# A change to a kernel

A Trainium2 kernel in raw Bass for eight cores. Each change is traced through the code before it is run; then its result is given, and at the end why.

## The inputs

From the reference program:

~~~python
kernel_name = 'mk_prb_d1_jaxref_1024_4d715f'
def setup_inputs(seed: int = 0):
    np.random.seed(seed)
    _w = jnp.asarray
    def _L0_attn_setup():
        import jax, jax.numpy as jnp
        import numpy as np
        NUM_HEADS = 16
        EPS = 1e-05
        key = jax.random.key(seed)
        ks = jax.random.split(key, 9)
        B, S, D = (2, 2048, 1024)
        s = 1.0 / np.sqrt(D)
        return {'x': jax.random.normal(ks[0], (B, S, D), dtype=jnp.float32), 'Wq': jax.random.uniform(ks[1], (D, D), jnp.float32, -s, s), 'bq': jax.random.uniform(ks[2], (D,), jnp.float32, -s, s), 'Wk': jax.random.uniform(ks[3], (D, D), jnp.float32, -s, s), 'bk': jax.random.uniform(ks[4], (D,), jnp.float32, -s, s), 'Wv': jax.random.uniform(ks[5], (D, D), jnp.float32, -s, s), 'bv': jax.random.uniform(ks[6], (D,), jnp.float32, -s, s), 'Wo': jax.random.uniform(ks[7], (D, D), jnp.float32, -s, s), 'bo': jax.random.uniform(ks[8], (D,), jnp.float32, -s, s)}
    _L0_attn_in = _L0_attn_setup()
    def _L0_ffn_setup():
        import jax, jax.numpy as jnp
        import numpy as np
        LN_EPS = 1e-12
        key = jax.random.key(seed)
        ks = jax.random.split(key, 8)
        B, S, H, I, E = (4, 2048, 1024, 4096, 8)
        sH = 1.0 / np.sqrt(H)
        sI = 1.0 / np.sqrt(I)
        return {'hidden_states': jax.random.normal(ks[0], (B, S, H), dtype=jnp.float32), 'Wr': jax.random.uniform(ks[1], (E, H), jnp.float32, -sH, sH), 'W1': jax.random.uniform(ks[2], (E, H, I), jnp.float32, -sH, sH), 'b1': jax.random.uniform(ks[3], (E, I), jnp.float32, -sH, sH), 'Wo': jax.random.uniform(ks[4], (I, H), jnp.float32, -sI, sI), 'bo': jax.random.uniform(ks[5], (H,), jnp.float32, -sI, sI), 'gamma': jnp.ones((H,), jnp.float32), 'beta': jnp.zeros((H,), jnp.float32)}
    _L0_ffn_in = _L0_ffn_setup()
    _d = {
        "L0_attn_x": _L0_attn_in["x"],
        "L0_attn_Wq": _L0_attn_in["Wq"],
        "L0_attn_bq": _L0_attn_in["bq"],
        "L0_attn_Wk": _L0_attn_in["Wk"],
        "L0_attn_bk": _L0_attn_in["bk"],
        "L0_attn_Wv": _L0_attn_in["Wv"],
        "L0_attn_bv": _L0_attn_in["bv"],
        "L0_attn_Wo": _L0_attn_in["Wo"],
        "L0_attn_bo": _L0_attn_in["bo"],
        "L0_ffn_Wr": _L0_ffn_in["Wr"],
        "L0_ffn_W1": _L0_ffn_in["W1"],
        "L0_ffn_b1": _L0_ffn_in["b1"],
        "L0_ffn_Wo": _L0_ffn_in["Wo"],
        "L0_ffn_bo": _L0_ffn_in["bo"],
        "L0_ffn_gamma": _L0_ffn_in["gamma"],
        "L0_ffn_beta": _L0_ffn_in["beta"],
    }
    _x0 = _d["L0_attn_x"]
    _d["L0_attn_x"] = jax.random.normal(jax.random.fold_in(jax.random.key(seed), 1), (4, 4096, 1024), dtype=_x0.dtype)
    del _x0
    return _d
~~~

## The kernel

This version passes the check below. Parts that the changes do not touch are left out, as marked.

~~~python
import numpy as np
import ml_dtypes
from contextlib import ExitStack
import concourse.bass as bass
import concourse.mybir as mybir
from concourse.bass_utils import run_bass_kernel_spmd
F32 = mybir.dt.float32
BF16 = mybir.dt.bfloat16
I32 = mybir.dt.int32
AF = mybir.ActivationFunctionType
ALU = mybir.AluOpType
AX = mybir.AxisListType.X
BF = ml_dtypes.bfloat16
D = 1024
S = 4096
T = 2048
NE = 8
NP = 8
CAPS = [296, 288, 284, 272, 264, 260, 256, 256]
BASE = [sum(CAPS[:r]) for r in range(NE + 1)]
NSLOT = BASE[NE]
NBLK = NSLOT // 128
NPASS = 8
XA = [(0, 296, 584)[r % 3] for r in range(NE)]
XR = 868
HR = 768
EPS1 = 1e-5
EPS3 = 1e-12
def groups_first():
    out = []
    for k in range(3):
        out.append([("Q", k), ("K", k), ("K", 4 + k), ("V", k), ("NQ", k), ("NK", k),
                    ("V", 4 + k), ("NK", 4 + k)])
    out.append([("Q", 3), ("K", 3), ("K", 7), ("NQ", 3), ("NK", 3), ("NK", 7), ("V", 3), ("V", 7)])
    return out
def groups_fill(g):
    out = [("Q", i) for i in range(4)] + [("K", i) for i in range(8)]
    out += [("V", 0), ("V", 1)] + [("NQ", i) for i in range(4)] + [("V", 2), ("V", 3)]
    out += [("NK", i) for i in range(4)] + [("V", 4), ("V", 5)]
    out += [("NK", i) for i in range(4, 8)] + [("V", 6), ("V", 7)]
    if g == 1:
        out.append(("RT", 0))
    return out
def n_units(kind):
    return 8 if kind in ("Q", "K", "V") else 1
def base_of(g):
    return 32 * g + (1 if g >= 2 else 0)
def index_of(g):
    seq = [x for blk in groups_first() for x in blk] if g == 0 else groups_fill(g)
    return {key: base_of(g) + i for i, key in enumerate(seq)}
def n_parts(kind):
    return {"V": 4, "RT": 2}.get(kind, 1)
def n_steps(kind):
    return {"Q": 8, "K": 8, "V": 2}.get(kind, 1)
def fill_plan(g):
    seq = groups_fill(g + 1)
    runs = []
    for i in range(0, len(seq), 2):
        two = tuple(seq[i:i + 2])
        kind = two[0][0]
        for part in range(n_parts(kind)):
            for phase in range(2):
                runs += [(two, part, phase, u) for u in range(n_steps(kind))]
        runs.append(None)
    def spread(rate):
        plan, at, credit = [[] for _ in range(128)], 0, 0.0
        for n in range(124):
            credit = min(credit + rate, 3.0)
            if at < len(runs) and runs[at] is None:
                at += 1
                continue
            while at < len(runs) and runs[at] and credit >= 1 and len(plan[n]) < 2:
                if plan[n] and plan[n][-1][:3] != runs[at][:3]:
                    break
                plan[n].append(runs[at])
                at += 1
                credit -= 1
        return plan, at >= len(runs) - 1
    rate = 1.0
    while not spread(rate)[1]:
        rate += 0.01
    return spread(rate)[0]
def build():
    nc = bass.Bass("TRN2", target_bir_lowering=False)
    x_h = nc.dram_tensor("xseq", [S, D], F32, kind="ExternalInput").ap()
    wq_h = nc.dram_tensor("wq_c", [NP, 128, 1024], F32, kind="ExternalInput").ap()
    wk_h = nc.dram_tensor("wk_c", [NP, 128, 1024], F32, kind="ExternalInput").ap()
    wv_h = nc.dram_tensor("wv_c", [NP, 128, 1024], F32, kind="ExternalInput").ap()
    wo_h = nc.dram_tensor("wo_c", [128, 8 * 1024], F32, kind="ExternalInput").ap()
    sm_h = nc.dram_tensor("small_c", [128, 24], F32, kind="ExternalInput").ap()
    b1_h = nc.dram_tensor("b1_c", [NE * 128, 32], F32, kind="ExternalInput").ap()
    wr_h = nc.dram_tensor("wr_c", [128, 256], F32, kind="ExternalInput").ap()
    w1_h = nc.dram_tensor("w1_c", [NE * 16, 128, 2048], F32, kind="ExternalInput").ap()
    wo2_h = nc.dram_tensor("wo2_c", [16, 128, 2048], F32, kind="ExternalInput").ap()
    bo_h = nc.dram_tensor("bo_b", [128, D], F32, kind="ExternalInput").ap()
    bo2_h = nc.dram_tensor("bo2_b", [128, D], F32, kind="ExternalInput").ap()
    ga_h = nc.dram_tensor("ga_b", [128, D], F32, kind="ExternalInput").ap()
    be_h = nc.dram_tensor("be_b", [128, D], F32, kind="ExternalInput").ap()
    y_h = nc.dram_tensor("y", [T, D], F32, kind="ExternalOutput").ap()
    xn_scr = nc.dram_tensor("xn_scr", [T, D], BF16, kind="Internal").ap()
    res_scr = nc.dram_tensor("res_scr", [T, D], F32, kind="Internal").ap()
    w1bf = nc.dram_tensor("w1bf", [NE * 16 * 128, 2048], BF16, kind="Internal").ap()
    wo2bf = nc.dram_tensor("wo2bf", [16, 128, 2048], BF16, kind="Internal").ap()
# ... lines 104 to 121 left out
    with ctx:
        E = ctx.enter_context
        def sb(stack, name, cols, dt):
            return stack.enter_context(nc.sbuf_tensor(name, [128, cols], dt))
# ... lines 126 to 137 left out
        def part(cols):
            used[0] += cols
            return tiny[:, used[0] - cols:used[0]]
# ... lines 141 to 171 left out
        xnT = sb(st_x, "xnT", 8 * S, BF16)
# ... lines 173 to 175 left out
        O_u = sb(st_a, "O_u", 16 * 1024, BF16)
# ... lines 177 to 196 left out
        E(nc.sbuf_tensor("ow_region", [128, 24 * 1024], BF16))
        st_w = ExitStack()
# ... lines 199 to 202 left out
        sums = sb(st_w, "sums", 512, F32)
# ... lines 204 to 225 left out
        ctok = sb(st_w, "ctok", 16, F32)
        st_w.close()
        st_w = ExitStack()
        sb(st_w, "upto_rec", 2048, F32)
        oneR = sb(st_w, "oneR", 2048, BF16)
        oneB = sb(st_w, "oneB", 16 * 3 * NBLK, BF16)
        lsum = sb(st_w, "lsum", 3 * NBLK, F32)
# ... lines 233 to 236 left out
        st_b = ExitStack()
        KT = [None, None]
        QT = [None, None]
        V = [None, None]
        KT[0] = sb(st_b, "KT0", S, BF16)
        QT[0] = sb(st_b, "QT0", T, BF16)
        V[0] = sb(st_b, "V0", 32 * 192, BF16)
        wqkv = [sb(st_b, f"wqkv{j}", 3072, BF16) for j in range(2)]
        sqq = sb(st_b, "sqq", 2048, BF16)
        st_c = ExitStack()
        KT[1] = sb(st_c, "KT1", S, BF16)
        QT[1] = sb(st_c, "QT1", T, BF16)
        V[1] = sb(st_c, "V1", 32 * 192, BF16)
        P = [sb(st_c, f"P{j}", 1024, BF16) for j in range(6)]
        st_c.close()
        st_c = ExitStack()
# ... lines 253 to 255 left out
        st_c.close()
        st_b.close()
        st_b = ExitStack()
        rt = [None] * 16
        for j in range(7, 16):
            rt[j] = sb(st_b, f"rt{j}", D, F32)
        bos = sb(st_b, "bos", D, F32)
# ... lines 263 to 265 left out
        st_b = ExitStack()
# ... lines 267 to 271 left out
        def ps(stack, name, cols, dt):
            return stack.enter_context(nc.psum_tensor(name, [128, cols], dt))
# ... lines 274 to 277 left out
        fb = [ps(pa, f"fb{j}", 512, F32) for j in range(2)]
# ... lines 279 to 289 left out
        def sem(name):
            return E(nc.semaphore(name))
# ... lines 292 to 295 left out
        s_ms = sem("s_ms")
# ... lines 297 to 304 left out
        s_xo = sem("s_xo")
        s_xp = sem("s_xp")
        s_rp = sem("s_rp")
        s_rc = sem("s_rc")
        s_rt = sem("s_rt")
        s_nr = sem("s_nr")
        s_xns = [sem(f"s_xns{j}") for j in range(2)]
        s_w = [sem(f"s_w{j}") for j in range(2)]
        s_F = sem("s_F")
        s_E = sem("s_E")
        s_E0 = sem("s_E0")
# ... lines 316 to 327 left out
        s_dst = sem("s_dst")
# ... lines 329 to 371 left out
        idx = [index_of(g) for g in range(NP)]
        plans = [fill_plan(g) for g in range(NP - 1)]
        n_groups = base_of(NP)
        pos_last = {g: max(idx[g].values()) for g in range(NP)}
        out_ve, out_se, n_ve, n_se = {}, {}, 0, 0
        for g in range(NP):
            for key, f in sorted(idx[g].items(), key=lambda kv: kv[1]):
# ... lines 379 to 392 left out
        def squares_upto(g, key):
            kind, i = key
            if g == 0:
                return 3 * (i % 4) + (1 if kind == "NQ" else 2 if i < 4 else 3)
            return 12 + 3 * (g - 1) + (1 if kind == "NQ" else 2 if i < 4 else 3)
        def square_slot(g, key):
            kind, i = key
            if g == 0:
                return 0 if kind == "NQ" else 1 if i < 4 else 2
            return i % 4
        def blocks_of_step(e):
            return list(range(BASE[e - 1] // 128, BASE[e] // 128)) if e >= 1 else []
        def loads_of_step(e):
            if e + 1 >= NE:
                return []
            return list(range(-(-BASE[e + 1] // 128), -(-BASE[e + 2] // 128)))
        def experts_upto(b):
            return next(e for e in range(1, NE + 1) if BASE[e] >= 128 * (b + 1))
# ... lines 411 to 428 left out
        def pool_order():
            at = pe_times()
            todo = [(at["Z", 2 * (k - 8) + 1], ("W", k)) for k in range(8, NE * 16)]
            todo += [(at["T", b - 3] + 1.0, ("XE", b)) for b in range(3, NBLK)]
            todo += [(at["Y", b - 3] + 7.0 if b >= 3 else at["Y", 0] - 12.0 - 8.0 * (2 - b), ("X", b))
                     for b in range(NBLK)]
            todo += [(at["Y", b] + 11.0, ("SC", b)) for b in range(NBLK)]
            todo += [(at["Y", b - 2] + 11.1 if b >= 2 else at["Y", 0] - 27.0 + 8.0 * b, ("RES", b))
                     for b in range(NBLK)]
            return [what for _, what in sorted(todo, key=lambda x: x[0])]
        block = E(nc.Block())
        def meet(eng):
            eng.sem_inc(b_in, 1)
            eng.wait_ge(b_go, 1)
            eng.sem_inc(b_out, 1)
        @block.sync
        def _(sy):
            for i in range(32):
                row = (i // 2) * 128 + (T if i % 2 else 0)
                if i >= 6:
                    sy.wait_ge(s_np if i % 2 else s_nm, i // 2 - 2)
                sy.dma_start(out=xt[i % 6][:, :], in_=x_h[row:row + 128, :]).then_inc(s_xl[i % 6], 16)
            sy.wait_ge(s_to, 16)
            sy.dma_start(out=iota, in_=iota_c[:, :]).then_inc(s_io, 16)
            sy.wait_ge(s_F, n_groups)
            sy.dma_start(out=bos[:, :], in_=bo_h[:, :]).then_inc(s_bos, 16)
            sy.wait_ge(s_wo2c, 16 * 16)
            for c in range(16):
                sy.wait_ge(s_P, 128 * (NP - 1) + 6 * c + 1)
                sy.dma_start(out=wo2[:, c * 2048:(c + 1) * 2048], in_=wo2bf[c]).then_inc(s_wo2, 16)
            for tt in range(16):
                sy.wait_ge(s_oa, tt + 1)
                grp = 0 if tt < 5 else 1 if tt < 12 else 2
                sy.dma_start(out=res_scr[tt * 128:(tt + 1) * 128, :], in_=rt[tt][:, :]).then_inc(s_rs[grp], 16)
                if tt == 8:
                    sy.wait_ge(s_rs[0], 16 * 5)
                    sy.dma_start(out=bo2s[:, :], in_=bo2_h[:, :]).then_inc(s_gb, 16)
            sy.wait_ge(s_op, 16)
            sy.dma_start(out=gas[:, :], in_=ga_h[:, :]).then_inc(s_gb, 16)
            sy.dma_start(out=bes[:, :], in_=be_h[:, :]).then_inc(s_gb, 16)
        def gp_gather_xe(ge, b):
            if b >= 3:
                ge.wait_ge(f_T, b - 2)
            ge.indirect_dma_start(
                out=xe[b % 3][:, :], out_offset=None, in_=xn_scr[:, :],
                in_offset=bass.IndirectOffsetOnAxis(idxg[:, b:b + 1], 0)).then_inc(f_g[b % 3], 16)
        def gp_gather_x(ge, b):
            if b >= 2:
                ge.wait_ge(f_xa, b - 1)
            ge.indirect_dma_start(
                out=xg[b % 2][:, :], out_offset=None, in_=x_h[0:T, :],
                in_offset=bass.IndirectOffsetOnAxis(idxg[:, b:b + 1], 0)).then_inc(f_xg[b % 2], 16)
        def gp_gather_res(ge, b):
            if b >= 2:
                ge.wait_ge(f_o, b - 1)
            ge.indirect_dma_start(
                out=rb[b % 2][:, :], out_offset=None, in_=res_scr[:, :],
                in_offset=bass.IndirectOffsetOnAxis(idxg[:, b:b + 1], 0)).then_inc(f_rb[b % 2], 16)
        def gp_scatter(ge, b):
            ge.wait_ge(f_o, b + 1)
            ge.indirect_dma_start(
                out=y_h[:, :], out_offset=bass.IndirectOffsetOnAxis(idxs[:, b:b + 1], 0),
                in_=xb[b % 3][:, :], in_offset=None,
                bounds_check=T - 1, oob_is_err=False).then_inc(f_sc[b % 3], 16)
        def gp_weights(ge, k):
            if k >= 8:
                ge.wait_ge(f_Z, 2 * (k - 8) + 2)
            ge.indirect_dma_start(
                out=w1r[k % 8][:, :], out_offset=None, in_=w1bf[:, :],
                in_offset=bass.IndirectOffsetOnAxis(widx[:, k:k + 1], 0)).then_inc(f_w[k % 8], 16)
# ... lines 499 to 512 left out
                    gp_gather_res(ge, i)
        @block.gpsimd
        def _(ge):
            def load_w(g):
                ge.dma_start(out=wqkv[g % 2][:, 0:1024], in_=wq_h[g]).then_inc(s_w[g % 2], 16)
                ge.dma_start(out=wqkv[g % 2][:, 1024:2048], in_=wk_h[g]).then_inc(s_w[g % 2], 16)
                ge.dma_start(out=wqkv[g % 2][:, 2048:3072], in_=wv_h[g]).then_inc(s_w[g % 2], 16)
            load_w(0)
            ge.memset(V[0][:, :].rearrange("p (c s) -> p c s", s=192)[:, :, 64:128], 1.0).then_inc(s_ms, 1)
            ge.memset(ones[:, :], 1.0).then_inc(s_ms, 1)
            ge.memset(smask[:, :], 1.0).then_inc(s_ms, 1)
            ge.wait_ge(s_ms, 3)
# ... lines 525 to 531 left out
                                 scalar2=nmp[j][:, 1:2], op0=ALU.mult, op1=ALU.add).then_inc(s_np, 1)
                ge.wait_ge(s_nm, t + 1)
                ge.dma_start(out=xn_scr[t * 128:(t + 1) * 128, :], in_=xnf[j][:, :]).then_inc(s_xns[j], 16)
            load_w(1)
            ge.wait_ge(s_np, 16)
            ge.memset(V[1][:, :].rearrange("p (c s) -> p c s", s=192)[:, :, 64:128], 1.0).then_inc(s_ms, 1)
            def cast_w1(k):
                if k >= 4:
                    ge.wait_ge(s_w1c[k % 4], 16 * (k // 4))
                ge.dma_start(out=w1bf[k * 128:(k + 1) * 128, :], in_=w1_h[k]).then_inc(s_w1c[k % 4], 16)
            for g in range(NP):
                if g + 2 < NP:
                    ge.wait_ge(s_F, pos_last[g] + 1)
                    load_w(g + 2)
                for c in range(18):
                    ge.wait_ge(s_P, 128 * g + 7 * c + 1)
                    i = 18 * g + c
                    if i < 96 and i % 6 == 5:
                        ge.dma_start(out=wo2bf[i // 6], in_=wo2_h[i // 6]).then_inc(s_wo2c, 16)
                    else:
# ... lines 552 to 599 left out
        def te_block_in(te, b):
            te.wait_ge(f_g[b % 3], 16 * (b // 3 + 1))
            if b >= 2:
                te.wait_ge(f_X, b - 1)
            for kc in range(8):
                ins = te.transpose(xp[b % 2][:, kc * 128:(kc + 1) * 128],
                                   xe[b % 3][:, kc * 128:(kc + 1) * 128], idb[:, :])
            ins.then_inc(f_T, 1)
# ... lines 608 to 660 left out
        def _(te):
            def unit(key, u):
                kind, i = key
                f = idx[0][key]
                bank = fb[f % 2]
                w = wqkv[0]
                if u == 0 and f >= 2:
                    if f - 2 in out_ve:
                        te.wait_ge(s_E, out_ve[f - 2])
                    else:
                        te.wait_ge(s_E0, out_se[f - 2])
                if kind in ("Q", "K"):
                    off = 0 if kind == "Q" else 1024
                    ins = te.matmul(bank[:, :], w[:, off + u * 128:off + (u + 1) * 128],
                                    xnT[:, u * S + i * 512:u * S + (i + 1) * 512],
                                    start=(u == 0), stop=(u == 7))
                elif kind == "V":
                    j = u // 2
                    for kc in range((u % 2) * 4, (u % 2) * 4 + 4):
                        tok = (4 * i + j) * 128
                        ins = te.matmul(bank[:, j * 128:(j + 1) * 128],
                                        xnT[:, kc * S + tok:kc * S + tok + 128],
                                        w[:, 2048 + kc * 128:2048 + (kc + 1) * 128],
                                        start=(kc == 0), stop=(kc == 7))
                else:
                    te.wait_ge(s_sqr, squares_upto(0, key))
# ... lines 687 to 689 left out
                if u == n_units(kind) - 1:
                    ins.then_inc(s_F, 1)
            halves = [0]
            def step(g, two, part, phase, u):
                kind = two[0][0]
                last = u == n_steps(kind) - 1
                w = wqkv[g % 2]
                if u == 0:
                    if phase == 0 and part == 0:
                        te.wait_ge(s_E, out_ve[idx[g][two[0]] - 1])
                        if kind in ("NQ", "NK"):
                            te.wait_ge(s_sqr, squares_upto(g, two[-1]))
                        if kind == "RT":
                            te.wait_ge(s_oh, 1)
                    elif phase == 1:
                        te.wait_ge(s_H, halves[0])
                for k in range(u * 4, u * 4 + 4) if kind == "V" else range(1):
                    for b, (_, i) in enumerate(two):
                        r0 = 64 * ((b + phase + part) % 2)
                        r1 = r0 + 64
                        if kind in ("Q", "K"):
                            off = (0 if kind == "Q" else 1024) + u * 128
                            ins = te.matmul(fb[b][:, :], w[r0:r1, off:off + 128],
                                            xnT[r0:r1, u * S + i * 512:u * S + (i + 1) * 512],
                                            start=(phase == 0 and u == 0), stop=(phase == 1 and last))
                        elif kind == "V":
                            tok = (4 * i + part) * 128
                            ins = te.matmul(fb[b][:, part * 128:(part + 1) * 128],
                                            xnT[r0:r1, k * S + tok:k * S + tok + 128],
                                            w[r0:r1, 2048 + k * 128:2048 + (k + 1) * 128],
                                            start=(phase == 0 and k == 0), stop=(phase == 1 and k == 7))
                        elif kind == "RT":
                            m = ones if part else up
                            ins = te.matmul(fb[b][:, part * 128:(part + 1) * 128], m[r0:r1, :], oh[r0:r1, :],
                                            start=(phase == 0), stop=(phase == 1))
                        else:
                            sl = square_slot(g, (kind, i))
                            ins = te.matmul(fb[b][:, :], bones[r0:r1, :], sqq[r0:r1, sl * 512:(sl + 1) * 512],
                                            start=(phase == 0), stop=(phase == 1))
                        if last and phase == 1 and part == n_parts(kind) - 1 and (kind != "V" or k == 7):
                            ins.then_inc(s_F, 1)
                if last and phase == 0:
                    ins.then_inc(s_H, 1)
                    halves[0] += 1
# ... lines 734 to 751 left out
            def project(key):
                for u in range(n_units(key[0])):
                    unit(key, u)
            for i in range(19):
                todo = []
                if i >= 7:
                    k, j = divmod(i - 7, 4)
                    todo = first[k][2 * j:2 * j + 2]
                    if j == 0:
                        te.wait_ge(s_w[0], 48)
                        te.wait_ge(s_xo, 4 * k + 4)
                        te.wait_ge(s_xp, 4 * k + 4)
                t = i - 1
# ... lines 765 to 792 left out
            def copied(f):
                if f > seen[0]:
                    if f in out_ve:
                        te.wait_ge(s_E, out_ve[f])
                    else:
                        te.wait_ge(s_E0, out_se[f])
                    seen[0] = f
# ... lines 800 to 812 left out
            def values(n, rows, h, x):
                c = n % 32
                lo = rows * 64
                first = rows == 0 if h == x else rows == 1
                return te.matmul(acc[h][:, :],
                                 V[(n // 128) % 2][lo:lo + 64, c * 192 + h * 64:c * 192 + h * 64 + 128],
                                 P[n % 6][lo:lo + 64, h * 512:(h + 1) * 512],
                                 start=(c == 0 and first), stop=(c == 31 and not first))
            def lists(k):
                if k == 0:
                    te.wait_ge(s_li, 1)
                    te.wait_ge(s_E, n_ve)
                for tt in range(4 * k, 4 * k + 4):
                    for h in range(2):
                        ins = te.matmul(fb[h][:, 0:3 * NBLK],
                                        oneR[h * 64:h * 64 + 64, tt * 128:(tt + 1) * 128],
                                        oneB[h * 64:h * 64 + 64, tt * 3 * NBLK:(tt + 1) * 3 * NBLK],
                                        start=(tt == 0), stop=(tt == 15))
                if k == 3:
                    ins.then_inc(s_lp, 1)
# ... lines 833 to 838 left out
            for p in range(513):
                n = 2 * p
                a = n - 2
                g, r = divmod(n, 128)
                x = (p + 1) % 2
                plan = [plans[g][r], plans[g][r + 1]] if g < NP - 1 else [[], []]
                if r == 0 and g < NP - 1:
                    te.wait_ge(s_w[(g + 1) % 2], 48 * ((g + 1) // 2 + 1))
                fresh = a >= 0 and a % 32 == 0 and a > 0
                if n + 2 < 1024:
                    te.wait_ge(s_P, n + 1)
# ... lines 850 to 857 left out
                    te.wait_ge(s_cp, a // 32)
                if a >= 0:
                    te.wait_ge(s_P, a + 2)
                    copied(idx[a // 128][("V", (a % 32) // 4)])
                    if a == 0:
                        te.wait_ge(s_lg, 1)
                    values(a, 0, x, x)
# ... lines 865 to 1020 left out
            def o_apply(tt):
                se.wait_ge(s_or, tt + 1)
                se.activation(out=rt[tt][:, :], in_=rt[tt][:, :], func=AF.Identity,
                              bias=nmr[tt % 2][:, :], scale=rs[tt % 2][:, :]).then_inc(s_oa, 1)
# ... lines 1025 to 1056 left out
        def ve_lists(ve, link, total, tok, out):
            link(ve.scalar_tensor_tensor(out=tok[:, :], in0=total[:, 2 * NBLK:3 * NBLK], scalar=128.0,
                                         in1=total[:, NBLK:2 * NBLK], op0=ALU.mult, op1=ALU.add))
            link(ve.scalar_tensor_tensor(out=out[:, :], in0=total[:, 0:NBLK], scalar=-float(T), in1=tok[:, :],
                                         op0=ALU.mult, op1=ALU.add))
            link(ve.tensor_scalar(out=idxs[:, :], in0=out[:, :], scalar1=float(T), scalar2=None, op0=ALU.add))
            ve.tensor_copy(out=idxg[:, :], in_=tok[:, :]).then_inc(f_ix, 1)
        def ve_rsqrt(ve, link, out, var):
            link(ve.tensor_scalar(out=out[:, :].bitcast(I32), in0=var[:, :].bitcast(I32),
                                  scalar1=-0.5, scalar2=1597463007.0, op0=ALU.mult, op1=ALU.add))
            for _ in range(3):
                link(ve.scalar_tensor_tensor(out=nta[:, :], in0=out[:, :], scalar=var[:, :],
                                             in1=out[:, :], op0=ALU.mult, op1=ALU.mult))
                link(ve.tensor_scalar(out=ntb[:, :], in0=nta[:, :], scalar1=-0.5, scalar2=1.5,
                                      op0=ALU.mult, op1=ALU.add))
                link(ve.tensor_tensor(out=out[:, :], in0=out[:, :], in1=ntb[:, :], op=ALU.mult))
# ... lines 1073 to 1129 left out
        def _(ve):
            chain = [0]
            def link(ins):
                ins.then_inc(s_d, 1)
                chain[0] += 1
                ve.wait_ge(s_d, chain[0])
            def copy_out(g, key):
                kind, i = key
                f = idx[g][key]
                bank = fb[(f - base_of(g)) % 2]
                ve.wait_ge(s_F, f + 1)
                if kind == "Q":
                    ve.tensor_scalar(out=QT[g % 2][:, i * 512:(i + 1) * 512], in0=bank[:, :],
                                     scalar1=bqs[:, g:g + 1], scalar2=None, op0=ALU.add).then_inc(s_E, 1)
                elif kind == "K":
                    ve.tensor_scalar(out=KT[g % 2][:, i * 512:(i + 1) * 512], in0=bank[:, :],
                                     scalar1=bks[:, g:g + 1], scalar2=None, op0=ALU.add).then_inc(s_E, 1)
                elif kind == "V":
                    ve.tensor_copy(
                        out=V[g % 2][:, :].rearrange("p (c h d) -> p c h d", h=3, d=64)[
                            :, 4 * i:4 * i + 4, 0:3:2, :],
                        in_=bank[:, :].rearrange("p (c h d) -> p c h d", h=2, d=64)).then_inc(s_E, 1)
                elif kind == "RT":
                    ve.tensor_copy(out=pc[:, :], in_=bank[:, 0:256]).then_inc(s_E, 1)
                else:
                    col = i if kind == "NQ" else 4 + i
                    ve.reduce_max(out=mx[:, col:col + 1], in_=bank[:, :], axis=AX).then_inc(s_E, 1)
            def square(src, lo, hi, slot):
                ve.tensor_tensor(out=sqq[:, slot * 512:slot * 512 + hi - lo], in0=src[:, lo:hi],
                                 in1=src[:, lo:hi], op=ALU.mult).then_inc(s_sqr, 1)
# ... lines 1160 to 1177 left out
            def prologue(key):
                if key[0] not in ("Q", "K"):
                    copy_out(0, key)
# ... lines 1181 to 1249 left out
            def by_rank(v):
                return v.unsqueeze(2).to_broadcast([128, 8, 8])
            def by_expert(v):
                return v.unsqueeze(1).to_broadcast([128, 8, 8])
            def by_token(v):
                return v.unsqueeze(2).to_broadcast([128, 8, 16])
# ... lines 1256 to 1327 left out
            def drain(q):
                ve.wait_ge(s_V, 16 * (q + 1))
                if q >= 1:
                    ve.wait_ge(s_O, q)
                ve.tensor_copy(out=stAB[:, :], in_=accAB[:, :]).then_inc(s_cp, 1)
# ... lines 1333 to 1366 left out
            for n in range(1024):
# ... lines 1368 to 1385 left out
                if g < NP - 1:
                    for key in done_at[g].get(r, []):
                        copy_out(g + 1, key)
                        f = idx[g + 1][key]
                        if key == ("K", 7):
                            ve.wait_ge(s_E, out_ve[f])
                            square(QT[(g + 1) % 2], 0, 2048, 0)
                        if key == ("NQ", 3):
# ... lines 1394 to 1399 left out
            def o_add(tt):
                ve.wait_ge(s_op, tt + 1)
                ve.tensor_tensor(out=rt[tt][:, :], in0=yp[tt % 2][:, :], in1=bos[:, :],
                                 op=ALU.add).then_inc(s_ob, 1)
            def o_scale(tt):
                ve.wait_ge(s_osq, tt + 1)
                if tt >= 2:
                    ve.wait_ge(s_oa, tt - 1)
                link(ve.reciprocal(out=rs[tt % 2][:, :], in_=sd[tt % 2][:, :]))
                ve.scalar_tensor_tensor(out=nmr[tt % 2][:, :], in0=mv[tt % 2][:, 0:1], scalar=-1.0,
                                        in1=rs[tt % 2][:, :], op0=ALU.mult, op1=ALU.mult).then_inc(s_or, 1)
# ... lines 1411 to 1446 left out
_NC_CACHE = {}
def _get_nc():
    if "nc" not in _NC_CACHE:
        _NC_CACHE["nc"] = build()
    return _NC_CACHE["nc"]
def kernel(L0_attn_x, L0_attn_Wq, L0_attn_bq, L0_attn_Wk, L0_attn_bk,
# ... lines 1453 to 1457 left out
    Wq = f(L0_attn_Wq, dtype=np.float32)
    Wk = f(L0_attn_Wk, dtype=np.float32)
    Wv = f(L0_attn_Wv, dtype=np.float32)
# ... lines 1461 to 1464 left out
    def qkv_lay(W):
        return np.ascontiguousarray(
            W.reshape(8, 128, 8, 128).transpose(2, 1, 0, 3).reshape(8, 128, 1024))
    def per_partition(b):
        return np.ascontiguousarray(f(b, dtype=np.float32).reshape(8, 128).T)
    def rows(b):
        return np.ascontiguousarray(np.broadcast_to(f(b, dtype=np.float32).reshape(1, D), (128, D)))
    wo_c = np.ascontiguousarray(
        Wo.reshape(8, 128, 1024).transpose(1, 0, 2).reshape(128, 8192))
    wrt_c = np.zeros((128, 8, 32), dtype=np.float32)
    wrt_c[:, :, 0:8] = Wr.T.reshape(8, 128, 8).transpose(1, 0, 2)
    wrt_c = np.ascontiguousarray(wrt_c.reshape(128, 256))
    w1_c = np.ascontiguousarray(
# ... lines 1478 to 1481 left out
        f(L0_ffn_b1, dtype=np.float32).reshape(8, 32, 128).transpose(0, 2, 1).reshape(1024, 32))
    small_c = np.ascontiguousarray(np.concatenate(
        [per_partition(L0_attn_bq), per_partition(L0_attn_bk), per_partition(L0_attn_bv)], axis=1))
    shared = dict(wq_c=qkv_lay(Wq), wk_c=qkv_lay(Wk), wv_c=qkv_lay(Wv), wo_c=wo_c,
                  w1_c=w1_c, wo2_c=wo2_c, small_c=small_c, b1_c=b1_c, wr_c=wrt_c,
                  bo_b=rows(L0_attn_bo), bo2_b=rows(L0_ffn_bo), ga_b=rows(L0_ffn_gamma),
                  be_b=rows(L0_ffn_beta))
# ... lines 1489 to 1507 left out
~~~

## The check

Each version is built for the chip and then run in the instruction-level simulator with its race detector on. The run must end, and the outputs must be finite and agree with the reference within bounds. A version can fail by a data race, a semaphore race, a deadlock, NaN or inf, wrong values, a read of memory that it has not written, or a refusal by the build. The simulator fills memory that was never written with NaN and refuses most reads of bytes that still belong to an earlier tile. The race detector takes semaphore waits and drains, with what follows from them, as order. Queue order serves between TensorE's matmuls and transposes, except in the row-tile case below; on another engine it does not order a compute instruction's write after an earlier compute instruction's read, whatever the distance. It also counts as data races, when nothing orders them, two engines on one PSUM bank and 32-partition quadrant, reads included; two matmuls from different row tiles of one tiling mode into one bank and quadrant; and two Pool instructions in which different Q7 cores both read or both write the same 16 partitions, the cores being counted from each operand's start partition. A wait on an engine's compute instruction covers its earlier compute instructions. Most reads of SBUF or PSUM bytes last written under another tensor's name are refused, padding included.

## Change 1, to the kernel above

~~~diff
--- before.py
+++ after.py
@@ -33,25 +33,42 @@
                     ("V", 4 + k), ("NK", 4 + k)])
     out.append([("Q", 3), ("K", 3), ("K", 7), ("NQ", 3), ("NK", 3), ("NK", 7), ("V", 3), ("V", 7)])
     return out
+def v_groups(g):
+    if g == 1:
+        return [("W", i) for i in range(16)]
+    if g <= 5:
+        return [("W", i) for i in range(8 * (g % 2), 8 * (g % 2) + 8)]
+    return [("V", i) for i in range(4 * (g % 2), 4 * (g % 2) + 4)]
+def v_source(g, c):
+    if g == 0 or g == 7:
+        return (0 if g == 0 else 6 + c // 16), ("V", c // 4)
+    return (1 if g <= 2 else 2 * ((g - 1) // 2) + c // 16), ("W", c // 2)
 def groups_fill(g):
-    out = [("Q", i) for i in range(4)] + [("K", i) for i in range(8)]
-    out += [("V", 0), ("V", 1)] + [("NQ", i) for i in range(4)] + [("V", 2), ("V", 3)]
-    out += [("NK", i) for i in range(4)] + [("V", 4), ("V", 5)]
-    out += [("NK", i) for i in range(4, 8)] + [("V", 6), ("V", 7)]
+    v = v_groups(g)
+    at = [0, 0, 2, 4] if g <= 5 else [0, 0, 2, 2]
+    if g == 1:
+        at = [2, 6, 8, 12]
+    elif g == 2:
+        at = [2, 2, 4, 6]
+    out = v[:at[0]] + [("Q", i) for i in range(4)] + [("K", i) for i in range(8)]
+    out += v[at[0]:at[1]] + [("NQ", i) for i in range(4)] + v[at[1]:at[2]]
+    out += [("NK", i) for i in range(4)] + v[at[2]:at[3]]
+    out += [("NK", i) for i in range(4, 8)] + v[at[3]:]
     if g == 1:
         out.append(("RT", 0))
     return out
 def n_units(kind):
     return 8 if kind in ("Q", "K", "V") else 1
+def groups_of(g):
+    return [x for blk in groups_first() for x in blk] if g == 0 else groups_fill(g)
 def base_of(g):
-    return 32 * g + (1 if g >= 2 else 0)
+    return sum(len(groups_of(j)) for j in range(g))
 def index_of(g):
-    seq = [x for blk in groups_first() for x in blk] if g == 0 else groups_fill(g)
-    return {key: base_of(g) + i for i, key in enumerate(seq)}
+    return {key: base_of(g) + i for i, key in enumerate(groups_of(g))}
 def n_parts(kind):
     return {"V": 4, "RT": 2}.get(kind, 1)
 def n_steps(kind):
-    return {"Q": 8, "K": 8, "V": 2}.get(kind, 1)
+    return {"Q": 8, "K": 8, "W": 8, "V": 2}.get(kind, 1)
 def fill_plan(g):
     seq = groups_fill(g + 1)
     runs = []
@@ -62,6 +79,9 @@
             for phase in range(2):
                 runs += [(two, part, phase, u) for u in range(n_steps(kind))]
         runs.append(None)
+        if two == (("NK", 2), ("NK", 3)) and g >= 5:
+            runs.append(None)
+    most = 4 if g == 0 else 2
     def spread(rate):
         plan, at, credit = [[] for _ in range(128)], 0, 0.0
         for n in range(124):
@@ -69,7 +89,7 @@
             if at < len(runs) and runs[at] is None:
                 at += 1
                 continue
-            while at < len(runs) and runs[at] and credit >= 1 and len(plan[n]) < 2:
+            while at < len(runs) and runs[at] and credit >= 1 and len(plan[n]) < most:
                 if plan[n] and plan[n][-1][:3] != runs[at][:3]:
                     break
                 plan[n].append(runs[at])
@@ -85,7 +105,7 @@
     x_h = nc.dram_tensor("xseq", [S, D], F32, kind="ExternalInput").ap()
     wq_h = nc.dram_tensor("wq_c", [NP, 128, 1024], F32, kind="ExternalInput").ap()
     wk_h = nc.dram_tensor("wk_c", [NP, 128, 1024], F32, kind="ExternalInput").ap()
-    wv_h = nc.dram_tensor("wv_c", [NP, 128, 1024], F32, kind="ExternalInput").ap()
+    wv_h = nc.dram_tensor("wv_c", [128, 8 * 1024], F32, kind="ExternalInput").ap()
     wo_h = nc.dram_tensor("wo_c", [128, 8 * 1024], F32, kind="ExternalInput").ap()
     sm_h = nc.dram_tensor("small_c", [128, 24], F32, kind="ExternalInput").ap()
     b1_h = nc.dram_tensor("b1_c", [NE * 128, 32], F32, kind="ExternalInput").ap()
@@ -226,6 +246,10 @@
         ctok = sb(st_w, "ctok", 16, F32)
         st_w.close()
         st_w = ExitStack()
+        sb(st_w, "upto_rec_too", 2048, F32)
+        V_late = sb(st_w, "V_late", 16 * 192, BF16)
+        st_w.close()
+        st_w = ExitStack()
         sb(st_w, "upto_rec", 2048, F32)
         oneR = sb(st_w, "oneR", 2048, BF16)
         oneB = sb(st_w, "oneB", 16 * 3 * NBLK, BF16)
@@ -237,16 +261,16 @@
         st_b = ExitStack()
         KT = [None, None]
         QT = [None, None]
-        V = [None, None]
         KT[0] = sb(st_b, "KT0", S, BF16)
         QT[0] = sb(st_b, "QT0", T, BF16)
-        V[0] = sb(st_b, "V0", 32 * 192, BF16)
-        wqkv = [sb(st_b, f"wqkv{j}", 3072, BF16) for j in range(2)]
+        V_a = sb(st_b, "V_a", 32 * 192, BF16)
+        wqk = sb(st_b, "wqk", 2048, BF16)
+        wv = [sb(st_b, f"wv{j}", 2048, BF16) for j in range(2)]
         sqq = sb(st_b, "sqq", 2048, BF16)
         st_c = ExitStack()
         KT[1] = sb(st_c, "KT1", S, BF16)
         QT[1] = sb(st_c, "QT1", T, BF16)
-        V[1] = sb(st_c, "V1", 32 * 192, BF16)
+        V_b = sb(st_c, "V_b", 32 * 192, BF16)
         P = [sb(st_c, f"P{j}", 1024, BF16) for j in range(6)]
         st_c.close()
         st_c = ExitStack()
@@ -256,6 +280,15 @@
         st_c.close()
         st_b.close()
         st_b = ExitStack()
+        def chunks(t):
+            return t.rearrange("p (c s) -> p c s", s=192)
+        VA = [chunks(V_a[:, j * 3072:(j + 1) * 3072]) for j in range(2)]
+        VB = [chunks(V_b[:, j * 3072:(j + 1) * 3072]) for j in range(2)]
+        Ot = O_u[:, :].rearrange("p (t s) -> p t s", s=1024)
+        VC = [Ot[:, :, 640 + 192 * j:832 + 192 * j] for j in range(2)]
+        VD = chunks(V_late[:, :])
+        V = [(VA[0], VA[1]), (VB[0], VB[1]), (VC[0], VC[1]), (VA[0], VB[0]),
+             (VA[1], VB[1]), (VC[1], VA[0]), (VD, VB[0]), (VA[1], VB[1])]
         rt = [None] * 16
         for j in range(7, 16):
             rt[j] = sb(st_b, f"rt{j}", D, F32)
@@ -309,7 +342,8 @@
         s_rt = sem("s_rt")
         s_nr = sem("s_nr")
         s_xns = [sem(f"s_xns{j}") for j in range(2)]
-        s_w = [sem(f"s_w{j}") for j in range(2)]
+        s_wqk = sem("s_wqk")
+        s_wv = [sem(f"s_wv{j}") for j in range(2)]
         s_F = sem("s_F")
         s_E = sem("s_E")
         s_E0 = sem("s_E0")
@@ -372,7 +406,6 @@
         idx = [index_of(g) for g in range(NP)]
         plans = [fill_plan(g) for g in range(NP - 1)]
         n_groups = base_of(NP)
-        pos_last = {g: max(idx[g].values()) for g in range(NP)}
         out_ve, out_se, n_ve, n_se = {}, {}, 0, 0
         for g in range(NP):
             for key, f in sorted(idx[g].items(), key=lambda kv: kv[1]):
@@ -513,12 +546,15 @@
                     gp_gather_res(ge, i)
         @block.gpsimd
         def _(ge):
-            def load_w(g):
-                ge.dma_start(out=wqkv[g % 2][:, 0:1024], in_=wq_h[g]).then_inc(s_w[g % 2], 16)
-                ge.dma_start(out=wqkv[g % 2][:, 1024:2048], in_=wk_h[g]).then_inc(s_w[g % 2], 16)
-                ge.dma_start(out=wqkv[g % 2][:, 2048:3072], in_=wv_h[g]).then_inc(s_w[g % 2], 16)
-            load_w(0)
-            ge.memset(V[0][:, :].rearrange("p (c s) -> p c s", s=192)[:, :, 64:128], 1.0).then_inc(s_ms, 1)
+            def load_wqk(g):
+                ge.dma_start(out=wqk[:, 0:1024], in_=wq_h[g]).then_inc(s_wqk, 16)
+                ge.dma_start(out=wqk[:, 1024:2048], in_=wk_h[g]).then_inc(s_wqk, 16)
+            def load_wv(j, lo, hi):
+                ge.dma_start(out=wv[j][:, 0:hi - lo], in_=wv_h[:, lo:hi]).then_inc(s_wv[j], 16)
+            load_wqk(0)
+            load_wv(1, 0, 1024)
+            ge.memset(VA[0][:, :, 64:128], 1.0)
+            ge.memset(VA[1][:, :, 64:128], 1.0).then_inc(s_ms, 1)
             ge.memset(ones[:, :], 1.0).then_inc(s_ms, 1)
             ge.memset(smask[:, :], 1.0).then_inc(s_ms, 1)
             ge.wait_ge(s_ms, 3)
@@ -532,19 +568,38 @@
                                  scalar2=nmp[j][:, 1:2], op0=ALU.mult, op1=ALU.add).then_inc(s_np, 1)
                 ge.wait_ge(s_nm, t + 1)
                 ge.dma_start(out=xn_scr[t * 128:(t + 1) * 128, :], in_=xnf[j][:, :]).then_inc(s_xns[j], 16)
-            load_w(1)
+            load_wv(0, 1024, 3072)
             ge.wait_ge(s_np, 16)
-            ge.memset(V[1][:, :].rearrange("p (c s) -> p c s", s=192)[:, :, 64:128], 1.0).then_inc(s_ms, 1)
+            ge.memset(VB[0][:, :, 64:128], 1.0)
+            ge.memset(VB[1][:, :, 64:128], 1.0).then_inc(s_ms, 1)
+            ge.wait_ge(s_F, max(idx[0]["K", 7], idx[0]["Q", 3]) + 1)
+            load_wqk(1)
+            ge.wait_ge(s_xo, 16)
+            ge.wait_ge(s_rp, 16)
+            ge.memset(VC[0][:, :, 64:128], 1.0)
+            ge.memset(VC[1][:, :, 64:128], 1.0).then_inc(s_ms, 1)
             def cast_w1(k):
                 if k >= 4:
                     ge.wait_ge(s_w1c[k % 4], 16 * (k // 4))
                 ge.dma_start(out=w1bf[k * 128:(k + 1) * 128, :], in_=w1_h[k]).then_inc(s_w1c[k % 4], 16)
             for g in range(NP):
-                if g + 2 < NP:
-                    ge.wait_ge(s_F, pos_last[g] + 1)
-                    load_w(g + 2)
                 for c in range(18):
                     ge.wait_ge(s_P, 128 * g + 7 * c + 1)
+                    if c == 1 and g == 0:
+                        ge.wait_ge(s_F, idx[0]["V", 7] + 1)
+                        load_wv(1, 3072, 5120)
+                    if c == 1 and g == 1:
+                        ge.wait_ge(s_F, idx[1]["W", 15] + 1)
+                        load_wv(0, 5120, 7168)
+                    if c == 1 and g == 3:
+                        ge.wait_ge(s_F, idx[3]["W", 15] + 1)
+                        load_wv(1, 7168, 8192)
+                    if c == 3 and g == 3:
+                        ge.wait_ge(s_dst, 1)
+                        ge.memset(VD[:, :, 64:128], 1.0).then_inc(s_ms, 1)
+                    if c == 12 and g + 2 < NP:
+                        ge.wait_ge(s_F, idx[g + 1]["K", 7] + 1)
+                        load_wqk(g + 2)
                     i = 18 * g + c
                     if i < 96 and i % 6 == 5:
                         ge.dma_start(out=wo2bf[i // 6], in_=wo2_h[i // 6]).then_inc(s_wo2c, 16)
@@ -663,7 +718,6 @@
                 kind, i = key
                 f = idx[0][key]
                 bank = fb[f % 2]
-                w = wqkv[0]
                 if u == 0 and f >= 2:
                     if f - 2 in out_ve:
                         te.wait_ge(s_E, out_ve[f - 2])
@@ -671,7 +725,7 @@
                         te.wait_ge(s_E0, out_se[f - 2])
                 if kind in ("Q", "K"):
                     off = 0 if kind == "Q" else 1024
-                    ins = te.matmul(bank[:, :], w[:, off + u * 128:off + (u + 1) * 128],
+                    ins = te.matmul(bank[:, :], wqk[:, off + u * 128:off + (u + 1) * 128],
                                     xnT[:, u * S + i * 512:u * S + (i + 1) * 512],
                                     start=(u == 0), stop=(u == 7))
                 elif kind == "V":
@@ -680,7 +734,7 @@
                         tok = (4 * i + j) * 128
                         ins = te.matmul(bank[:, j * 128:(j + 1) * 128],
                                         xnT[:, kc * S + tok:kc * S + tok + 128],
-                                        w[:, 2048 + kc * 128:2048 + (kc + 1) * 128],
+                                        wv[1][:, kc * 128:(kc + 1) * 128],
                                         start=(kc == 0), stop=(kc == 7))
                 else:
                     te.wait_ge(s_sqr, squares_upto(0, key))
@@ -690,12 +744,17 @@
                 if u == n_units(kind) - 1:
                     ins.then_inc(s_F, 1)
             halves = [0]
+            def v_buffer(g):
+                return {1: 0, 2: 1, 3: 1, 4: 0, 5: 0, 6: 1, 7: 1}[g]
             def step(g, two, part, phase, u):
                 kind = two[0][0]
                 last = u == n_steps(kind) - 1
-                w = wqkv[g % 2]
                 if u == 0:
                     if phase == 0 and part == 0:
+                        if two[0] == ("Q", 0):
+                            te.wait_ge(s_wqk, 32 * (g + 1))
+                        if two[0] == v_groups(g)[0]:
+                            te.wait_ge(s_wv[v_buffer(g)], {1: 16, 2: 32, 3: 32, 4: 32, 5: 32, 6: 48, 7: 48}[g])
                         te.wait_ge(s_E, out_ve[idx[g][two[0]] - 1])
                         if kind in ("NQ", "NK"):
                             te.wait_ge(s_sqr, squares_upto(g, two[-1]))
@@ -703,21 +762,29 @@
                             te.wait_ge(s_oh, 1)
                     elif phase == 1:
                         te.wait_ge(s_H, halves[0])
-                for k in range(u * 4, u * 4 + 4) if kind == "V" else range(1):
+                for k in range(u * 4, u * 4 + 4) if kind == "V" else range(2) if kind == "W" else range(1):
                     for b, (_, i) in enumerate(two):
                         r0 = 64 * ((b + phase + part) % 2)
                         r1 = r0 + 64
                         if kind in ("Q", "K"):
                             off = (0 if kind == "Q" else 1024) + u * 128
-                            ins = te.matmul(fb[b][:, :], w[r0:r1, off:off + 128],
+                            ins = te.matmul(fb[b][:, :], wqk[r0:r1, off:off + 128],
                                             xnT[r0:r1, u * S + i * 512:u * S + (i + 1) * 512],
                                             start=(phase == 0 and u == 0), stop=(phase == 1 and last))
                         elif kind == "V":
                             tok = (4 * i + part) * 128
                             ins = te.matmul(fb[b][:, part * 128:(part + 1) * 128],
                                             xnT[r0:r1, k * S + tok:k * S + tok + 128],
-                                            w[r0:r1, 2048 + k * 128:2048 + (k + 1) * 128],
+                                            wv[1][r0:r1, k * 128:(k + 1) * 128],
                                             start=(phase == 0 and k == 0), stop=(phase == 1 and k == 7))
+                        elif kind == "W":
+                            j, kc = u // 4, 2 * (u % 4) + k
+                            r0 = 64 * ((b + phase + j) % 2)
+                            tok = (2 * i + j) * 128
+                            ins = te.matmul(fb[b][:, j * 256:(j + 1) * 256],
+                                            xnT[r0:r0 + 64, kc * S + tok:kc * S + tok + 128],
+                                            wv[v_buffer(g)][r0:r0 + 64, kc * 256:(kc + 1) * 256],
+                                            start=(phase == 0 and kc == 0), stop=(phase == 1 and kc == 7))
                         elif kind == "RT":
                             m = ones if part else up
                             ins = te.matmul(fb[b][:, part * 128:(part + 1) * 128], m[r0:r1, :], oh[r0:r1, :],
@@ -726,7 +793,7 @@
                             sl = square_slot(g, (kind, i))
                             ins = te.matmul(fb[b][:, :], bones[r0:r1, :], sqq[r0:r1, sl * 512:(sl + 1) * 512],
                                             start=(phase == 0), stop=(phase == 1))
-                        if last and phase == 1 and part == n_parts(kind) - 1 and (kind != "V" or k == 7):
+                        if last and phase == 1 and part == n_parts(kind) - 1 and (k == {"V": 7, "W": 1}.get(kind, 0)):
                             ins.then_inc(s_F, 1)
                 if last and phase == 0:
                     ins.then_inc(s_H, 1)
@@ -758,7 +825,8 @@
                     k, j = divmod(i - 7, 4)
                     todo = first[k][2 * j:2 * j + 2]
                     if j == 0:
-                        te.wait_ge(s_w[0], 48)
+                        te.wait_ge(s_wqk, 32)
+                        te.wait_ge(s_wv[1], 16)
                         te.wait_ge(s_xo, 4 * k + 4)
                         te.wait_ge(s_xp, 4 * k + 4)
                 t = i - 1
@@ -815,7 +883,7 @@
                 lo = rows * 64
                 first = rows == 0 if h == x else rows == 1
                 return te.matmul(acc[h][:, :],
-                                 V[(n // 128) % 2][lo:lo + 64, c * 192 + h * 64:c * 192 + h * 64 + 128],
+                                 V[n // 128][c // 16][lo:lo + 64, c % 16, h * 64:h * 64 + 128],
                                  P[n % 6][lo:lo + 64, h * 512:(h + 1) * 512],
                                  start=(c == 0 and first), stop=(c == 31 and not first))
             def lists(k):
@@ -842,8 +910,10 @@
                 g, r = divmod(n, 128)
                 x = (p + 1) % 2
                 plan = [plans[g][r], plans[g][r + 1]] if g < NP - 1 else [[], []]
-                if r == 0 and g < NP - 1:
-                    te.wait_ge(s_w[(g + 1) % 2], 48 * ((g + 1) // 2 + 1))
+                if n == 128 * 2:
+                    te.wait_ge(s_ms, 6)
+                if n == 128 * 6:
+                    te.wait_ge(s_ms, 7)
                 fresh = a >= 0 and a % 32 == 0 and a > 0
                 if n + 2 < 1024:
                     te.wait_ge(s_P, n + 1)
@@ -858,7 +928,8 @@
                     te.wait_ge(s_cp, a // 32)
                 if a >= 0:
                     te.wait_ge(s_P, a + 2)
-                    copied(idx[a // 128][("V", (a % 32) // 4)])
+                    filled, key = v_source(a // 128, a % 32)
+                    copied(idx[filled][key])
                     if a == 0:
                         te.wait_ge(s_lg, 1)
                     values(a, 0, x, x)
@@ -1133,6 +1204,8 @@
                 ins.then_inc(s_d, 1)
                 chain[0] += 1
                 ve.wait_ge(s_d, chain[0])
+            def v_slots(v):
+                return v.rearrange("p c (h d) -> p c h d", d=64)[:, :, 0:3:2, :]
             def copy_out(g, key):
                 kind, i = key
                 f = idx[g][key]
@@ -1145,10 +1218,17 @@
                     ve.tensor_scalar(out=KT[g % 2][:, i * 512:(i + 1) * 512], in0=bank[:, :],
                                      scalar1=bks[:, g:g + 1], scalar2=None, op0=ALU.add).then_inc(s_E, 1)
                 elif kind == "V":
+                    c = 4 * (i % 4)
                     ve.tensor_copy(
-                        out=V[g % 2][:, :].rearrange("p (c h d) -> p c h d", h=3, d=64)[
-                            :, 4 * i:4 * i + 4, 0:3:2, :],
+                        out=v_slots(V[g if g == 0 else 7][i // 4][:, c:c + 4, :]),
                         in_=bank[:, :].rearrange("p (c h d) -> p c h d", h=2, d=64)).then_inc(s_E, 1)
+                elif kind == "W":
+                    c = 2 * (i % 8)
+                    low = {1: 1, 2: 3, 3: 3, 4: 5, 5: 5}[g]
+                    both = bank[:, :].rearrange("p (c q h d) -> p c q h d", q=2, h=2, d=64)
+                    ve.tensor_copy(out=v_slots(V[low][i // 8][:, c:c + 2, :]), in_=both[:, :, 0, :, :])
+                    ve.tensor_copy(out=v_slots(V[low + 1][i // 8][:, c:c + 2, :]),
+                                   in_=both[:, :, 1, :, :]).then_inc(s_E, 1)
                 elif kind == "RT":
                     ve.tensor_copy(out=pc[:, :], in_=bank[:, 0:256]).then_inc(s_E, 1)
                 else:
@@ -1387,7 +1467,7 @@
                     for key in done_at[g].get(r, []):
                         copy_out(g + 1, key)
                         f = idx[g + 1][key]
-                        if key == ("K", 7):
+                        if key == ("K", 3):
                             ve.wait_ge(s_E, out_ve[f])
                             square(QT[(g + 1) % 2], 0, 2048, 0)
                         if key == ("NQ", 3):
@@ -1471,6 +1551,11 @@
         return np.ascontiguousarray(np.broadcast_to(f(b, dtype=np.float32).reshape(1, D), (128, D)))
     wo_c = np.ascontiguousarray(
         Wo.reshape(8, 128, 1024).transpose(1, 0, 2).reshape(128, 8192))
+    wv8 = qkv_lay(Wv).reshape(8, 128, 8, 128)
+    wv_c = np.ascontiguousarray(np.concatenate(
+        [wv8[0].reshape(128, 1024)]
+        + [wv8[p:p + 2].transpose(1, 2, 0, 3).reshape(128, 2048) for p in (1, 3, 5)]
+        + [wv8[7].reshape(128, 1024)], axis=1))
     wrt_c = np.zeros((128, 8, 32), dtype=np.float32)
     wrt_c[:, :, 0:8] = Wr.T.reshape(8, 128, 8).transpose(1, 0, 2)
     wrt_c = np.ascontiguousarray(wrt_c.reshape(128, 256))
@@ -1482,7 +1567,7 @@
         f(L0_ffn_b1, dtype=np.float32).reshape(8, 32, 128).transpose(0, 2, 1).reshape(1024, 32))
     small_c = np.ascontiguousarray(np.concatenate(
         [per_partition(L0_attn_bq), per_partition(L0_attn_bk), per_partition(L0_attn_bv)], axis=1))
-    shared = dict(wq_c=qkv_lay(Wq), wk_c=qkv_lay(Wk), wv_c=qkv_lay(Wv), wo_c=wo_c,
+    shared = dict(wq_c=qkv_lay(Wq), wk_c=qkv_lay(Wk), wv_c=wv_c, wo_c=wo_c,
                   w1_c=w1_c, wo2_c=wo2_c, small_c=small_c, b1_c=b1_c, wr_c=wrt_c,
                   bo_b=rows(L0_attn_bo), bo2_b=rows(L0_ffn_bo), ga_b=rows(L0_ffn_gamma),
                   be_b=rows(L0_ffn_beta))
~~~

### Trace

1. The diff, in order.
- `v_groups`, `v_source`, `groups_fill`, `base_of`, `n_steps`, `fill_plan`: new kind "W" (two head pairs at once, 8 steps, one part); up to 4 runs a slot for g=0.
- `wv_h`: now [128, 8192].
- SBUF: `V_late`, `V_a`, `V_b`, `wqk`, `wv[2]`; V becomes views VA, VB, VC (inside `O_u`) and VD.
- Semaphores: `s_w` becomes `s_wqk` and `s_wv[2]`; `pos_last` is removed.
- Pool: `load_wqk`, `load_wv`, and memsets of the ones columns on `s_ms`.
- TensorE `unit`, `step`, `values`: new operands and waits, plus a "W" branch into `fb[b]`.
- VectorE `copy_out`: W split into two copies; the square trigger moves to K 3.
- Host: `wv_c`.

2. Does the host layout match the W operand? `wv8[p:p+2].transpose(1, 2, 0, 3)` puts column kc*256 + q*128 + col, for pairs 1-2, 3-4 and 5-6. The loads take 1024:3072, 3072:5120 and 5120:7168, then 7168:8192 for pair 7. `wv[...][.., kc*256:(kc+1)*256]` gives 256 columns, q major, and `copy_out` splits by q. It matches.

3. Are `wv` counts and reuse right? Buffer 1 gets pair 0 (16), 3-4 (32) and 7 (48); buffer 0 gets 1-2 (16) and 5-6 (32). The `step` table is 1:16, 2:32, 3:32, 4:32, 5:32, 6:48, 7:48, with buffers 0,1,1,0,0,1,1. Each reload waits `s_F` for the last reader: V 7 of fill 0, W 15 of fill 1, W 15 of fill 3. Closed by those waits.

4. Is `wqk`, now a single buffer, overwritten while in use? `load_wqk(g + 2)` follows `ge.wait_ge(s_F, idx[g + 1]["K", 7] + 1)`, and Q precedes K in every fill, so all readers are done. The reader waits for 32*(g+1), which needs loads 0 to g. For g=1 that is 64, reached by `load_wqk(1)`. It holds.

5. Are V views rewritten while values still read them? Fill 2 (during g=1) writes V[3][0]=VA[0] and V[4][0]=VA[1], last read as V[0]. Fill 3 writes VB after g=1; fill 4 writes VC[1] and VD after g=2; fill 5 writes VA[0] and VB[0] after g=3; fills 6 and 7 write VA[1] and VB[1] after g=4. Each copy waits `s_F` on a matmul issued after those reads, which covers them. `v_source` agrees: g=3, c=20 gives fill 3, W 10; g=7, c=31 gives fill 7, V 7. Closed.

6. Does each W group keep its two banks' matmuls in order? The lines are `j, kc = u // 4, 2 * (u % 4) + k` and `r0 = 64 * ((b + phase + j) % 2)`. For W, `n_parts` is 1, so a pair runs phase 0 u=0..7, then phase 1 u=0..7. By hand for bank `fb[0]`:
- phase 0, u=0..3: j=0, rows 0-63, columns 0-255.
- phase 0, u=4..7: j=1, rows 64-127, columns 256-511.
- phase 1, u=0..3: j=0, rows 64-127.
- phase 1, u=4..7: j=1, rows 0-63.
The row tile of one bank changes at u=3 to u=4 in both phases, as well as between phases.

7. What orders the change at u=4? The waits in `step` sit under `if u == 0:`; `te.wait_ge(s_H, halves[0])` guards only the start of phase 1, and `s_H` is incremented only after the last step of phase 0. At u=4 there is none. The V form differs: its row is (b+phase+part)%2, so part 0 phase 1 and part 1 phase 0 share a row tile, and each real change falls on the `s_H` wait. W lost that property, because j moves inside a phase.

8. Could other waits in the loop supply the order? Fill 1 holds 8 W pairs × 16 = 128 runs, 32 for Q, 64 for K, 12 for norms and 4 for RT: 240 runs plus separators in 124 slots, a rate near 2 or above. `most` is 4 for g=0, and a slot breaks only on a change of (two, part, phase). Runs u=3 and u=4 share that triple, so with credit over 2 some slots hold both with nothing between. Where they fall in neighbouring slots, the `s_P` waits are for an earlier exp, whose scores precede the latest runs; that cannot order all of the eight pairs and two phases. The exact emission around `plan` is partly left out, but a `step` call itself contains no wait at u=4.

9. Is it a conflict under the rules? Both matmuls write all 128 partitions of `fb[0]`, 512 F32 = one 2 KiB bank, from row tiles 0 and 64. The Trainium skill's PSUM page says different row tiles are not able to access one bank at the same time and that software must synchronise them. TensorE queue order does not serve across row tiles of one tiling mode in one bank and quadrant. The different columns of j=0 and j=1 do not help, since the unit is bank × quadrant. Followed to a failure.

10. Do accumulation bits also break? `start=(phase == 0 and kc == 0)` fires at j=0 and again at j=1, before phase 1 of j=0. The PSUM page says such a start clears the bits of the whole 2 KiB bank in the written quadrants. Phase 1, j=0, kc=0 then finds clear bits and overwrites columns 0-255, losing half of the contraction for even chunks. This is a finite wrong V for pairs 1 to 6, deterministic, but likely visible only in the outputs.

11. Do `s_ms` counts close? Printed increments are VA 1, ones 2, smask 3, VB 4, VC 5, VD 6, while TensorE waits 6 at n=256 and 7 at n=768. An increment in left-out lines would make these exact; without one, n=256 would wait on VD, which Pool fills only in g=3, a hang. Those lines are not printed, and the point is reached only after all of g=0.

12. Other places. The VC columns of `O_u`, 640 onward, belong to pairs 5 to 7; VC[0] is last read at g=2 and VC[1] (832-1023) at g=5. `V_late` overlaps `oneR` and `oneB`; their writing lines are left out. Pairing in fill 1: 2, 4, 8, 4, 4, 2, 4, 4, 4, 4, then RT; all even, so bank parity holds.

13. Weighing: the row-tile switch at u=4 lies in the first W pairs, during group 0, before any output exists and before n=256. The cleared bits make wrong values certain. The forecast is that the race detector reports a PSUM conflict between row tiles first, with wrong values next in line and the `s_ms` hang behind them.

Verdict before the run: it fails with a data race (chance of passing: 4 in 100).

### Result

The version failed with a data race.

~~~text
PsumBankConflict: PSUM bank conflict (core 0): PE WRITE(fb0) and the earlier PE WRITE(fb0) both use PSUM bank 6, partitions 0-31, and nothing orders them: the earlier instruction is PE instruction #787 and engine PE is only synchronized with PE instructions through #768. PSUM collision: two Tensor Engine matmuls from different row tiles (stationary operands at SBUF partitions 0 and 64, tiling mode 64x128) write the same PSUM bank quadrant (partitions 0-127 and 0-127) without ordering. The PE array runs different row tiles of one tiling mode concurrently; on trn2 this is NRT error 1004 (PSUM_COLLISION) at 4 or more fp32 columns per matmul and silently wrong sums at 1-2 columns.
Prior Instruction I-2939 :  PE Matmult out=[dt.float32@fb0_set:[[512, 128], [1, 256]]] in=[dt.bfloat16@wv0_set+1792:[[2048, 64], [1, 256]], dt.bfloat16@xnT_set+28672:[[32768, 64], [1, 128]]] start_tensor_calc=False stop_tensor_calc=False tile_size=(64, 128) tile_position=(0, 0) 
Current Instruction I-2941 :  PE Matmult out=[dt.float32@fb0_set+256:[[512, 128], [1, 256]]] in=[dt.bfloat16@wv0_set+131072:[[2048, 64], [1, 256]], dt.bfloat16@xnT_set+2097280:[[32768, 64], [1, 128]]] start_tensor_calc=True stop_tensor_calc=False tile_size=(64, 128) tile_position=(64, 0) 
~~~

## Trying a fix

Steps 6 and 7 found it: prior I-2939 is row tile 0 with `j=0`, `kc=7`; current I-2941 is row tile 64 with `j=1`, `kc=0`, on `fb0`. Rows must stay fixed within a phase, and step 10's second start must go, leaving one per bank.

~~~diff
--- before.py
+++ after.py
@@ -780,10 +780,9 @@
                         elif kind == "W":
                             j, kc = u // 4, 2 * (u % 4) + k
-                            r0 = 64 * ((b + phase + j) % 2)
                             tok = (2 * i + j) * 128
                             ins = te.matmul(fb[b][:, j * 256:(j + 1) * 256],
                                             xnT[r0:r0 + 64, kc * S + tok:kc * S + tok + 128],
                                             wv[v_buffer(g)][r0:r0 + 64, kc * 256:(kc + 1) * 256],
-                                            start=(phase == 0 and kc == 0), stop=(phase == 1 and kc == 7))
+                                            start=(phase == 0 and u == 0 and k == 0), stop=(phase == 1 and kc == 7))
                         elif kind == "RT":
                             m = ones if part else up
~~~

With `part` 0 the earlier `r0` line gives one row tile per phase and bank, and the only change falls on the `s_H` wait. The single start clears the whole bank, so `j=1` first overwrites and phase 1 adds to both halves. The plan and its counts stay. The risks are the `s_ms` counts, which likely gain one in left-out lines, and the overlaps of `V_late` and `O_u`. Chance of passing: 80 in 100.

The patched version stopped with an error in the simulator.

~~~text
RuntimeError: I-3003: start=False matmul into fb0 outside an open accumulation group in that PSUM bank (none started, already stopped, or the data belongs to another group): missing start=True?
~~~

### A second try, on top of the first

The row-tile fault is gone, and the patch fell short: it left one start per bank but two stops. The message names I-3003, a `start=False` matmul into `fb0` outside an open group. I-2941, the first `j=1` write of phase 0, is now also `start=False` and was accepted, so one group may span both column halves. In phase 1, `kc` reaches 7 at u=3, where `stop=(phase == 1 and kc == 7)` closes that group. At u=4 the `j=1` half adds with `start=False` after the stop. That I-3003 is this matmul is likely, since the emission between runs is partly left out. The repair has to supply one stop, on the last matmul of the bank: phase 1, u=7, k=1. A second start instead would clear the bits again. The Q, K, V, RT and norm branches pair each start with its stop.

~~~diff
--- before.py
+++ after.py
@@ -784,5 +784,5 @@
                                             xnT[r0:r0 + 64, kc * S + tok:kc * S + tok + 128],
                                             wv[v_buffer(g)][r0:r0 + 64, kc * 256:(kc + 1) * 256],
-                                            start=(phase == 0 and u == 0 and k == 0), stop=(phase == 1 and kc == 7))
+                                            start=(phase == 0 and u == 0 and k == 0), stop=(phase == 1 and last and k == 1))
                         elif kind == "RT":
                             m = ones if part else up
~~~

The group now opens at phase 0, u=0, k=0 and closes at phase 1, u=7, k=1, the matmul that also increments `s_F` for its bank, so all 32 matmuls lie inside it and the copies read it closed. The sums do not change, since a stop alters no data. What stays open is what the first run never reached: the `s_ms` counts and the reuse of `O_u` and `V_late`. Chance of passing: 82 in 100.

The patched version passed the check.

The pass confirms one row tile per phase and one group over both column halves; the patched version was not run on a chip. The fault is cured, with no wait added and no part of the change given up. The second edit alone settles bookkeeping: by the PSUM page a stop changes nothing. "Rows must stay fixed within a phase" is too strong: a wait at the flip would also order it. Placing I-3003 rested on left-out emission, as that try said.

## Why change 1 failed

The deciding rule, from the PSUM page and the message, is that different row tiles of one tiling mode may not write one bank and quadrant unordered. Before the change "V" kept each flip on the `s_H` wait. A chip could be harmed: error 1004 was measured at 4 or more fp32 columns. The second fault's rule is the simulator's: as the message puts it for this kernel's matmuls, a `start=False` matmul needs a group still open in its bank.

The trace in hindsight. Steps 6 and 7 decided it, down to u=3 against u=4.

Step 6 is false in its last words, "as well as between phases": by its own list, u=7 of phase 0 and u=0 of phase 1 both use rows 64-127 for `fb[0]`, so the one `s_H` wait stands where no flip is.

Step 1 is false: "up to 4 runs a slot for g=0". `credit = min(credit + rate, 3.0)` allows 3 at most.

Step 13 is false: "the `s_ms` hang behind them". A hang at n=256 would stop the run before any output, so ahead of wrong values.

The patched version keeps the `s_ms` lines and passed, so step 11's doubt closes: some left-out line must add the missing increment.

Step 10's second fault holds by the PSUM page, but no run showed it alone. The first try already removed the start of j=1, in the same patch that fixed the rows. Its words "visible only in the outputs" are in doubt, since the first try's message shows that the simulator also follows the groups.

Step 8's claim on neighbouring slots and step 12's on `O_u` columns rest on left-out lines.

To carry over. When matmuls of alternating row tiles are regrouped into longer runs on one PSUM bank, check that every row-tile flip in one quadrant of it falls on a wait or drain that covers the earlier tile's matmuls, that no new start in that bank comes before another column range there has finished accumulating, and that a group shared by several ranges is stopped only at its last matmul.
